# A change to a kernel

A Trainium2 kernel in raw Bass. Each change is traced through the code before it is run; then its result is given, and at the end why.

## The inputs

From the reference program:

~~~python
kernel_name = 'mk_adaln_ffn_d2_seqx_r8_590d56'
~~~

The reference program's inputs, by name, type and shape:

~~~text
x: float32 [16, 128, 256]
cond_2048: float32 [16, 256]
L0_cond_Wq: float32 [128, 128]
L0_cond_Wo: float32 [128, 128]
L0_ffn_lut: float32 [16]
L0_ffn_gate_idx: int32 [688, 256]
L0_ffn_up_idx: int32 [688, 256]
L0_ffn_down_idx: int32 [256, 688]
L1_cond_W_emb: float32 [256, 512]
L1_cond_b_emb: float32 [512]
L1_cond_g_norm: float32 [256]
L1_cond_W_qkv: float32 [256, 768]
L1_cond_g_q: float32 [16]
L1_cond_g_k: float32 [16]
L1_cond_W_out: float32 [256, 256]
L1_ffn_Wr: float32 [256, 4]
L1_ffn_br: float32 [4]
L1_ffn_Wg: float32 [4, 256, 1024]
L1_ffn_Wu: float32 [4, 256, 1024]
L1_ffn_Wd: float32 [4, 1024, 256]
~~~

## The kernel

This version passes the check below. Parts that the changes do not touch are left out, as marked.

~~~python
from contextlib import ExitStack
import numpy as np
import concourse.bass as bass
from concourse import mybir
F32 = mybir.dt.float32
BF16 = mybir.dt.bfloat16
I32 = mybir.dt.int32
ALU = mybir.AluOpType
ACT = mybir.ActivationFunctionType
AX = mybir.AxisListType
P = 128
B, D, T = 16, 128, 256
KT = T // P
# ... lines 14 to 16 left out
INTER = 688
MT = -(-INTER // P)
MLAST = INTER - (MT - 1) * P
# ... lines 20 to 25 left out
CH = 512
TPC = CH // P
SLOTS = TOK // P + E - 1
ROW = 2 * T + 1
REST = ROW - T
NEG = 1e30
PBITS = P.bit_length() - 1
MUP = 64
GCOLS = KT * MT * P
UCOLS = KT * (MT - 1) * P
LG = 8
LPC = 512 // (2 * LG)
LCOLS = LPC * LG
LUSED = GCOLS + UCOLS + MT * T
LCH = -(-LUSED // LCOLS)
WCOLS = LCH * LCOLS
LHOT = LPC * P
C_ID, C_TRI, C_EV, C_SEL = 0, P, 2 * P, 2 * P + 1
HS = 32
# ... lines 45 to 54 left out
C_N = C_BV + B
def constants():
    c = np.zeros((P, C_N), np.float32)
    p = np.arange(P)
    c[:, C_ID:C_ID + P] = np.eye(P)
    c[:, C_TRI:C_TRI + P] = p[:, None] < p[None, :]
    r = p % 64
    c[:, C_SEL:C_SEL + HS] = p[:, None] % HS == np.arange(HS)
    c[:, C_EV] = (r == ROW_MAX) | (r == ROW_MAX_LOW) | (r == ROW_ABSENT)
    c[:, C_ROWS:C_ROWS + SLOTS] = np.arange(SLOTS)
    c[:, C_V] = p % LUT
    c[:, C_G:C_G + LG] = p[:, None] // LUT == np.arange(LG)
    c[:, C_R:C_R + P] = np.arange(P)
    c[:, C_T] = p
    c[:, C_BV:C_BV + B] = P * (np.arange(B) - B)
    return c
def program(nc, x, cond, condT, consts, wqT, woT, lut, idx_all, w_emb, b_emb, g_norm, w_qkv, g_q, g_k,
            w_out, w_outT, w_r, b_r, w_all, out, tok_x, tok_r, idx_low):
    with ExitStack() as ctx:
# ... lines 74 to 78 left out
        cst = sb("cst", [P, C_N])
        ident = cst[:, C_ID:C_ID + P]
        identb = sb("identb", [P, P], BF16)
        ones = sb("ones", [P, P])
        ck = sb("ck", [P, KT, B])
        rows = sb("rows", [P, B, ROW])
        HALF = E * KT * FF
        arena = sb("arena", [P, 3 * HALF])
        at = [0]
        def f32(*shape):
            n = int(np.prod(shape))
            v = arena[:, at[0]:at[0] + n]
            at[0] += n
            return v
        def bf(*shape):
            n = int(np.prod(shape)) // 2
            v = arena[:, at[0]:at[0] + n].bitcast(BF16)
            at[0] += n
            return v
        w_parts = arena[:].bitcast(BF16).rearrange("p (k h c) -> p k h c", k=3, h=2)
        (wg_hi, wg_lo), (wu_hi, wu_lo), (wd_hi, wd_lo) = ([w_parts[:, k, h, :] for h in range(2)] for k in range(3))
        SUB = HALF // B
        by_matrix = w_all.rearrange("p (k c) -> p k c", k=3)
        xall = f32(B, T).rearrange("p (b t) -> p b t", b=B)
        mk = f32(2, T).rearrange("p (b t) -> p b t", b=2)
        present = bf(2, T).rearrange("p (b t) -> p b t", b=2)
        at_c = at[0]
        c_hi = bf(KT, TOK).rearrange("p (k t) -> p k t", k=KT)
        c_lo = bf(KT, TOK).rearrange("p (k t) -> p k t", k=KT)
        at_w0 = at[0]
        w0t = bf(2, WCOLS).rearrange("p (h c) -> p h c", h=2)
        w0_hi, w0_lo = w0t[:, 0, :], w0t[:, 1, :]
        idx = arena[:, at_w0:at_w0 + WCOLS].bitcast(I32)
        idxb = arena[:, at_c:at_c + WCOLS // 2].bitcast(BF16)
        at_lookup = at[0]
        spread = bf(2, LHOT).rearrange("p (a c) -> p a c", a=2)
        hot = bf(2, LHOT).rearrange("p (a c) -> p a c", a=2)
# ... lines 116 to 131 stand in the diff
        def part(shape, dt=F32):
            n = int(np.prod(shape[1:])) * (1 if dt == F32 else 2) // (1 if dt == F32 else 4)
            v = small[:, small_at[0]:small_at[0] + n]
            small_at[0] += n
            assert small_at[0] <= SMALL
            if dt != F32:
                v = v.bitcast(dt)
            names = "abcd"[:len(shape) - 1]
            if len(names) == 1:
                return v
            return v.rearrange(f"p ({' '.join(names)}) -> p {' '.join(names)}", **dict(zip(names, shape[1:])))
        wq1 = sb("wq1", [P, P])
        sel = sb("sel", [P, 2, 2, 2, 16, 4], BF16)
        ph = sb("ph", [P, T], BF16)
        pl = sb("pl", [P, T], BF16)
        wo1 = sb("wo1", [P, P])
        lutc = sb("lutc", [P, 2])
        lutw = sb("lutw", [P, 2, LG], BF16)
        nbig = sb("nbig", [P, KT, B])
        xs = part([P, 2, T])
        xm = part([P, 2, T])
        minus_row = sb("minus_row", [P, P], BF16)
        qs = part([P, 2, PAIRS * T], BF16)
        ks = part([P, 2, PAIRS * T], BF16)
        nmax = sb("nmax", [P, PAIRS, 2, KT])
        mcol = part([P, KT, PAIRS, P], BF16)
# ... lines 158 to 162 left out
        rden = sb("rden", [P, 2 * T // HS])
        cT = wst[:, 2, FF - 2 * T:FF - T]
        c_out = wst[:, 2, FF - T:FF]
        sil = wst[:, 0, :].rearrange("p (n t) -> p n t", n=2)
        hf = wst[:, 1, :].rearrange("p (n t) -> p n t", n=2)
# ... lines 168 to 173 left out
        wqkv = sb("wqkv", [P, KT, 3 * T])
# ... lines 175 to 202 left out
        wz = sb("wz", [P, 1])
# ... lines 204 to 211 left out
        cnt = sb("cnt", [P, E], I32)
        ntile = sb("ntile", [P, E])
        first = sb("first", [P, E])
        place = sb("place", [P, B, E])
        slotf = sb("slotf", [P, B])
        slot = sb("slot", [P, B], I32)
        tef = sb("tef", [P, SLOTS])
        te = sb("te", [P, SLOTS], I32)
        pad = wst[0:1, 2, 0:REST]
        within = sb("within", [P, B], I32)
        tile_of = sb("tile_of", [P, B], I32)
        bsel = sb("bsel", [P, B, 2, SLOTS], BF16)
        tokn = sb("tokn", [P, SLOTS], I32)
        small_at[0] = 0
        turned_odd = part([P, FF])
        xin = part([P, 2, T])
        xres = part([P, 2, REST])
        asel = part([P, B, P], BF16)
        eq = part([P, B, SLOTS])
        gs, hh = probs[:, 0, :], probs[:, 1, :]
        hT = [b.bitcast(BF16).rearrange("p (a f t) -> p a f t", a=2, f=FT) for b in (probs[:, 2, :], turned_odd)]
        h_high, h_low = (part([P, FF], BF16) for n in range(2))
        xT_hi, xT_lo = (probs[:, 3, n * T:(n + 1) * T].bitcast(BF16).rearrange("p (n t) -> p n t", n=2) for n in range(2))
        yo = probs[:, 3, 512:1024].rearrange("p (n t) -> p n t", n=2)
        S = {}
# ... lines 237 to 247 stand in the diff
            "wst00", "wst10", "wst01", "wst11", "wsh0", "wsh1", "wsl0", "wsl1", "wdh0", "wdh1", "wdt0", "wdt1", "wdl",
            "rv", "r", "rx", "rp", "te", "slot", "rows", "asel", "bsel", "inv", "tokn",
            "xld0", "xld1", "res0", "res1", "tT", "th", "tl", "gu", "gs", "uu", "hm", "hr", "hs", "turned_high0", "turned_high1", "turned_low0", "turned_low1", "y", "yo", "so0", "so1")
        def unless_first(engine, semaphore, count):
            if not (isinstance(count, int) and count <= 0):
                engine.wait_ge(semaphore, count)
        def hot_rows(c):
            return idx_low[:, bass.ds(c * LHOT, LHOT)].unsqueeze(1).broadcast_to([LG, LUT, LHOT])
        block = ctx.enter_context(nc.Block())
        LAST = B - 1
        U = B // 2
        @block.sync
        def _(sp):
            def load_x(b, par):
                sp.dma_start(xs[:, par, :], x[bass.ds(b, 1)].rearrange("b d t -> d (b t)")).then_inc(S[f"xs{par}"], 16)
            def load_mask(b, par):
                if not (isinstance(b, int) and b < 2):
                    sp.wait_ge(S["present"], b - 1)
                sp.dma_start(mk[:, par, :], cond[bass.ds(b, 1), :].broadcast_to([P, T])).then_inc(S[f"mk{par}"], 16)
            sp.dma_start(xall[:, 0:2], x[0:2].rearrange("b d t -> d b t")).then_inc(S["x"], 16)
            load_mask(0, 0)
            sp.dma_start(wq1[:], wqT).then_inc(S["wq"], 16)
            sp.dma_start(cst[:], consts).then_inc(S["cst"], 16)
            load_mask(1, 1)
            sp.dma_start(idx, idx_all.rearrange("g (v c) -> (g v) c", v=LUT)).then_inc(S["idx"], 16)
            sp.dma_start(xall[:, 2:4], x[2:4].rearrange("b d t -> d b t")).then_inc(S["x_mid"], 16)
            load_mask(2, 0)
            load_mask(3, 1)
            sp.dma_start(wo1[:], woT).then_inc(S["wo1"], 16)
            sp.dma_start(xall[:, 4:B], x[4:B].rearrange("b d t -> d b t")).then_inc(S["x_rest"], 16)
# ... lines 278 to 289 left out
            sp.wait_ge(S["pad"], 32)
# ... lines 291 to 299 left out
            sp.wait_ge(S["x1"], B)
            def keep_tokens(b):
                sp.wait_ge(S["te3"], b + 1)
                sp.dma_start(tok_x[bass.ds(b * P, P), :], rows[:, bass.ds(b, 1), 0:T].rearrange("p b t -> p (b t)")
                             ).then_inc(S["kept"], 16)
# ... lines 305 to 312 left out
            sp.dma_start(tok_r[0:TOK, 0:T].rearrange("(b p) t -> p b t", p=P), rows[:, :, T:2 * T]).then_inc(S["keep"], 16)
# ... lines 314 to 322 left out
            sp.wait_ge(S["rows"], 1)
            sp.dma_start(tok_r[0:TOK, T:REST].rearrange("(b p) t -> p b t", p=P), rows[:, :, 2 * T:ROW], allow_slow_non_contiguous=True).then_inc(S["wkept"], 16)
# ... lines 325 to 333 left out
        def _(pool):
            nc.gpsimd.memset(ones[:], 1.0).then_inc(S["ones"], 1)
            nc.gpsimd.memset(wz[:], 0.0).then_inc(S["ones"], 1)
            nc.gpsimd.memset(pad, 0.0).then_inc(S["ones"], 1)
            def context_parts(b):
# ... lines 339 to 341 left out
                nc.gpsimd.tensor_tensor(c_hi[:, :, o], c32, wz[:].unsqueeze(2).broadcast_to([P, KT, P]), ALU.add
                                        ).then_inc(S["ch"], 1)
                pool.wait_ge(S["ch"], b + 1)
                nc.gpsimd.tensor_tensor(c_lo[:, :, o], c32, c_hi[:, :, o], ALU.subtract).then_inc(S["cl"], 1)
            def projected(b, par, half):
# ... lines 347 to 349 left out
                nc.gpsimd.tensor_copy(present[:, par, :], mk[:, par, :]).then_inc(S["present"], 1)
            def body(i, par, half, before=True, after=True):
# ... lines 352 to 361 left out
            nc.gpsimd.memset(vu[:], 1.0).then_inc(S["ones"], 1)
            nc.gpsimd.memset(weps[:], EPS).then_inc(S["eps"], 1)
            pool.wait_ge(S["idx"], 16)
            nc.gpsimd.tensor_copy(idxb, idx).then_inc(S["idxc"], 1)
            pool.wait_ge(S["idxc"], 1)
            pool.dma_start(idx_low.rearrange("g (v c) -> (g v) c", v=LUT), idxb).then_inc(S["idxs"], 16)
            pool.wait_ge(S["x_mid"], 16)
            pool.wait_ge(S["pq"], 2)
            projected(2, 0, 1)
            pool.wait_ge(S["idxs"], 16)
            for c in range(2):
                pool.dma_start(spread[:, c, :], hot_rows(c)).then_inc(S[f"hot_first{c}"], 16)
            body(1, 1, 1, before=False)
            pool.wait_ge(S["x_rest"], 16)
            body(2, 0, 2)
            with pool.Fori(1, U - 2) as u:
                body(2 * u + 1, 1, u + 1)
                body(2 * u + 2, 0, u + 2)
            body(LAST - 2, 1, U - 1)
            for dst, src in ((wemb[:], w_emb.rearrange("(k p) n -> p k n", p=P)), (bemb[:], b_emb), (gnorm[:], g_norm),
# ... lines 382 to 385 left out
                pool.dma_start(dst, src).then_inc(S["small3"], 16)
            pool.dma_start(wqkv[:], w_qkv.rearrange("(k p) n -> p k n", p=P)).then_inc(S["wqkv"], 16)
            body(LAST - 1, 0, 0, after=False)
            body(LAST, 1, 0, after=False)
            context_parts(LAST - 1)
            context_parts(LAST)
            pool.wait_ge(S["ones"], 4)
            pool.dma_start(tok_x[TOK:TOK + 1, :], pad[:, 0:T]).then_inc(S["pad"], 16)
            pool.dma_start(tok_r[TOK:TOK + 1, :], pad).then_inc(S["pad"], 16)
            pool.wait_ge(S["lmm"], LCH)
            for n in range(2):
                o = slice(n * HALF // 2, (n + 1) * HALF // 2)
                pool.dma_start(wd_hi[:, o], by_matrix[:, 2, o]).then_inc(S[f"wdh{n}"], 16)
            pool.wait_ge(S["x1"], B)
# ... lines 400 to 418 left out
                                        bass.IndirectOffsetOnAxis(ap=tokn[:, j:j + 1], axis=0)).then_inc(S[f"res{j % 2}"], 16)
            def scatter_out(j):
                pool.wait_ge(S["yo"], j + 1)
                pool.indirect_dma_start(out, bass.IndirectOffsetOnAxis(ap=tokn[:, j:j + 1], axis=0),
                                        yo[:, j % 2, :], None, bounds_check=TOK - 1,
                                        oob_is_err=False).then_inc(S[f"so{j % 2}"], 16)
            pool.wait_ge(S["pad"], 32)
            pool.wait_ge(S["kept"], 16 * B)
            pool.wait_ge(S["tokn"], 1)
            gather_in(0)
            gather_in(1)
            pool.wait_ge(S["keep"], 16)
            pool.wait_ge(S["wkept"], 16)
            gather_rest(0)
            for j in range(SLOTS):
                if j + 2 < SLOTS:
                    gather_in(j + 2)
                if j >= 1:
                    scatter_out(j - 1)
                if j + 1 < SLOTS:
                    gather_rest(j + 1)
            scatter_out(SLOTS - 1)
            for j in range(2):
                pool.wait_ge(S[f"so{j}"], 16 * ((SLOTS - j + 1) // 2))
        @block.scalar
        def _(act):
# ... lines 445 to 451 stand in the diff
            def high(b):
                act.wait_ge(S["pp"], b + 1)
                unless_first(act, S["pq"], 2 * b)
                nc.scalar.copy(ph[:], PA[:, 0:T]).then_inc(S["ph"], 1)
            def stacks(b, par, h):
                o = slice(h * 512, (h + 1) * 512)
                act.wait_ge(S["pq"], 2 * b + h + 1)
                if not (isinstance(b, int) and b < 2):
                    act.wait_ge(S["st"], 8 * (b - 2) + 4 + 4 * h)
                both = PA[:].rearrange("p (n k t) -> p n k t", n=2, k=2)
                nc.scalar.copy(qs[:, par, o].rearrange("p (n t) -> p n t", n=2), both[:, :, 0, :]).then_inc(S["k3"], 1)
                nc.scalar.activation(ks[:, par, o].rearrange("p (n t) -> p n t", n=2), both[:, :, 1, :], ACT.Identity,
                                     bias=cst[:, C_EV:C_EV + 1]).then_inc(S["k3"], 1)
            def values(b, par):
                act.wait_ge(S["v"], b + 1)
                if not (isinstance(b, int) and b < 2):
                    act.wait_ge(S["ctx"], b - 1)
                nc.scalar.copy(vu[:, par, :, :, 0:DK0], PD[:, 0:T].rearrange("p (k h d) -> p k h d", k=KT, h=H0)
                               ).then_inc(S["vu"], 1)
            def exps(b, c, s):
                unless_first(act, S["ctx"], b)
                act.wait_ge(S["st"], 8 * b + 2 * c + (1 - s) + 1)
                o = slice(s * 512, (s + 1) * 512)
                nc.scalar.activation(probs[:, c, o], PC[:, o], ACT.Exp, scale=SCALE0).then_inc(S["ex"], 1)
            def context_out(b):
# ... lines 477 to 483 left out
            def load_hot(c, par):
                act.wait_ge(S["onehot"], c - 1)
# ... lines 486 to 490 left out
            act.wait_ge(S["ones"], 4)
            def body(i, par, before=True, after=True, first=False):
# ... lines 493 to 515 left out
            body(1, 1, before=False)
            load_hot(2, 0)
            body(2, 0, first=True)
            with act.Fori(1, U - 1) as u:
                body(2 * u + 1, 1)
                body(2 * u + 2, 0)
            body(LAST, 1, after=False)
# ... lines 523 to 530 left out
            def sum_squares(b):
                act.wait_ge(S["x1"], b + 1)
                unless_first(act, S["ssq"], b)
                fixed()
                nc.scalar.activation(sqx[:].unsqueeze(1), rows[:, bass.ds(b, 1), T:2 * T], ACT.Square,
                                     scale=T ** -0.5, accum_out=ssq[:, bass.ds(b, 1)]).then_inc(S["ssq"], 1)
            def gated(c, m):
                k = MT * c + m
                act.wait_ge(S["g"], k + 1)
                unless_first(act, S["hf"], k - 1)
                nc.scalar.activation(sil[hidden_rows(m), m % 2, :],
                                     PA[0:P if m < MT - 1 else MLAST, (m % 2) * 512:(m % 2 + 1) * 512], ACT.Silu).then_inc(S["sil"], 1)
            def rounded(c, m):
                k = MT * c + m
                act.wait_ge(S["hf"], k + 1)
                unless_first(act, S["dn"], k + 1 - MT)
                nc.scalar.copy(h_hi[hidden_rows(m), m, :], hf[hidden_rows(m), m % 2, :]).then_inc(S["hh"], 1)
            def gate_chunk(c, between):
                for m in range(MT):
                    gated(c, m)
                    if c == TOK // CH - 1 and m == MT - 1:
# ... lines 552 to 554 left out
            def scaled(b):
                unless_first(act, S["xt3"], b)
                fixed()
                nc.scalar.activation(xr.unsqueeze(1), rows[:, bass.ds(b, 1), T:2 * T], ACT.Copy, scale=rstd[:, bass.ds(b, 1)]
# ... lines 559 to 585 left out
            def exps1(b, par, c):
# ... lines 587 to 589 left out
                nc.scalar.activation(probs[:, 2 * par + c, :], PA[:], ACT.Exp, scale=DK1 ** -0.5, bias=gb[:]
# ... lines 591 to 595 left out
            def result(b):
                act.wait_ge(S["t3"], b + 1)
                fixed()
                nc.scalar.copy(rows[:, bass.ds(b, 1), 0:T], PD[:, 512:512 + T].unsqueeze(1)).then_inc(S["te3"], 1)
# ... lines 600 to 602 left out
            def meanwhile2(m):
                if m == 2:
                    totals(1)
                if m == MT - 1:
# ... lines 607 to 630 left out
            for m in range(2, MT):
# ... lines 632 to 638 left out
            def seeds(b):
# ... lines 640 to 643 left out
                nc.scalar.activation(rs[:], rs[:], ACT.Exp, scale=-0.5).then_inc(S["seed"], 1)
            def row_seeds():
                o = slice(B // 2, B)
# ... lines 647 to 649 left out
                nc.scalar.activation(rstd[:, o], rstd[:, o], ACT.Exp, scale=-0.5).then_inc(S["row_seed"], 1)
# ... lines 651 to 687 left out
            nc.scalar.activation(ex[:], ex[:], ACT.Exp).then_inc(S["rx"], 1)
# ... lines 689 to 695 left out
            def rounded(j, par, half):
# ... lines 697 to 700 left out
                nc.scalar.copy(h_high, hh).then_inc(S["hr"], 1)
# ... lines 702 to 716 left out
        def _(pe):
            mm = nc.tensor.matmul
            pe.wait_ge(S["sel"], 5)
            pe.wait_ge(S["minus_row"], 2)
            pe.wait_ge(S["cst"], 16)
            pe.wait_ge(S["init"], 2)
            pe.wait_ge(S["wq"], 16)
            def project(b, par):
                pe.wait_ge(S["xm"], b + 1)
                unless_first(pe, S["k3"], 4 * b)
                mm(PA[:, 0:T], wq1[:], xm[:, par, :], start=True, stop=True).then_inc(S["pp"], 1)
            def place(b, par, h):
                if h == 0:
                    pe.wait_ge(S["ph"], b + 1)
                    pe.wait_ge(S["pl"], b + 1)
                    pe.wait_ge(S["present"], b + 1)
                else:
                    pe.wait_ge(S["k3"], 4 * b + 2)
                def part(k, n, low):
                    r = slice((2 * h + n) * HS, (2 * h + n + 1) * HS)
                    return mm(PA[:, n * 512 + k * T:n * 512 + (k + 1) * T], sel[r, k, low].rearrange("p s d g -> p (s d g)"),
# ... lines 738 to 742 left out
                for n in range(2):
                    r = slice((2 * h + n) * HS, (2 * h + n) * HS + 1)
                    ins = mm(PA[:, n * 512 + T:n * 512 + 2 * T], minus_row[r, :], present[r, par, :],
                             start=False, stop=True)
                ins.then_inc(S["pq"], 1)
            def project_v(b, par, half):
                pe.wait_ge(S[f"xs{par}"], 16 * (half + 1))
                unless_first(pe, S["cq"], b)
                for kt in range(KT):
                    ins = mm(PD[:, kt * P:(kt + 1) * P], xs[:, par, kt * P:(kt + 1) * P], wq1[:], start=True, stop=True)
                ins.then_inc(S["v"], 1)
            def scores(b, par, c, s):
                pe.wait_ge(S["k3"], 4 * b + 2 * (c // 2) + 2)
                unless_first(pe, S["max"], 8 * b + 2 * c + s - 1)
                r = slice(64 * s, 64 * s + 64)
                for qt in range(KT):
                    ins = mm(PB[:, s * 512 + qt * T:s * 512 + (qt + 1) * T],
# ... lines 760 to 762 left out
            def scores_T(b, par, c, s):
# ... lines 764 to 766 left out
                r = slice(64 * s, 64 * s + 64)
                for n in range(2):
                    pr = 2 * pp + n
                    ins = mm(PC[:, s * 512 + n * T:s * 512 + (n + 1) * T],
# ... lines 771 to 773 left out
            def contexts(b, par, pp):
# ... lines 775 to 777 left out
                for kt in range(KT):
                    for h in range(GROUP):
                        s, n = h % 2, h // 2
                        o = s * 512 + n * T
                        ins = mm(PD[h * HS:(h + 1) * HS, pp * T:(pp + 1) * T], vu[:, par, kt, GROUP * pp + h, :],
# ... lines 783 to 785 left out
            def look_up(c, par, parts=range(4)):
                if 0 in parts:
                    pe.wait_ge(S["onehot"], c + 1)
# ... lines 789 to 792 left out
                for j in range(parts[0] * LPC // 4, (parts[-1] + 1) * LPC // 4):
                    ins = mm(bank[:, :, j * LG:(j + 1) * LG], hot[:, par, j * P:(j + 1) * P],
# ... lines 795 to 806 left out
            def outputs0(b):
                pe.wait_ge(S["ct"], b + 1)
                pe.wait_ge(S["vu"], min(b + 2, B) if isinstance(b, int) else b + 2)
                for qt in range(KT):
                    ins = mm(PD[:, T + qt * P:T + (qt + 1) * P], cT[:, qt * P:(qt + 1) * P], wo1[:], start=True, stop=True)
# ... lines 812 to 821 left out
            pe.wait_ge(S["init"], 2)
            max_rows(0)
            pe.wait_ge(S["ones"], 4)
            def body(i, par, half, before=True, after=True, first=False):
# ... lines 826 to 856 left out
            body(1, 1, 0, before=False)
            pe.wait_ge(S["lutw"], 2)
            pe.wait_ge(S["wo1"], 16)
            body(2, 0, 0, first=True)
            with pe.Fori(1, U - 1) as u:
                body(2 * u + 1, 1, u)
                body(2 * u + 2, 0, u)
            body(LAST, 1, U - 1, after=False)
            def norm_and_router():
                pe.wait_ge(S["small3"], 16 * 9)
                pe.wait_ge(S["ck"], 16)
                pe.wait_ge(S["ex"], 8 * B)
                for m in range(4):
                    for kt in range(KT):
                        ins = mm(PC[:, m * B:(m + 1) * B], wemb[:, kt, m * P:(m + 1) * P], ck[:, kt, :],
# ... lines 872 to 874 left out
                for m in range(KT):
                    for kt in range(KT):
                        ins = mm(PC[:, 512 + m * E:512 + (m + 1) * E], w2T[:, kt, m * P:(m + 1) * P], wr[:, kt, :],
                                 start=(kt == 0), stop=(kt == KT - 1))
                ins.then_inc(S["w2r"], 1)
            def half(c, m, which, bank, done):
# ... lines 881 to 886 left out
                    pe.wait_ge(S["max"], 8 * B)
                unless_first(pe, S["hf"], MT * c + m - 1)
                tok = slice(c * CH, (c + 1) * CH)
                k = 0
                for kt in range(KT):
                    for w, v in ((w0_hi, c_hi), (w0_hi, c_lo), (w0_lo, c_hi)):
                        ins = mm(bank[:, (m % 2) * 512:(m % 2 + 1) * 512], w0(w, which, kt, m), v[:, kt, tok],
                                 start=(k == 0), stop=(k == 3 * KT - 1))
                        k += 1
                ins.then_inc(S[done], 1)
            def gate(c, m):
                half(c, m, 0, PA, "g")
            def up(c, m):
                half(c, m, 1, PB, "u")
            def gate_up(c, m):
                gate(c, m)
                if m < MT - 1:
                    up(c, m)
            def down(c, m):
                r = hidden_rows(m)
                pe.wait_ge(S["hl"], MT * c + m + 1)
                if m == 0 and c == 0:
                    pe.wait_ge(S["gcol"], 4)
                    pe.wait_ge(S["w2"], 1)
                    pe.wait_ge(S["w0"], LCH)
                for t in range(TPC):
# ... lines 913 to 921 stand in the diff
                down(c - 1, MT - 1)
                between(0)
                for m in range(1, MT):
                    gate_up(c, m)
                    down(c, m - 1)
                    between(m)
            def turn_x(b, bank=PB):
                pe.wait_ge(S["xr"], b + 1)
                unless_first(pe, S["v1"], b - 1 if bank is PB else b)
                for kt in range(KT):
                    ins = pe.transpose(bank[:, 768 + kt * P:768 + (kt + 1) * P], xr[:, kt * P:(kt + 1) * P], ident)
                ins.then_inc(S["xt3"], 1)
            def queries_keys(b, bank=PB):
                pe.wait_ge(S["xnT"], 2 * b + 2)
                unless_first(pe, S["qkn"], 2 * b)
                for kt in range(KT):
                    ins = mm(bank[:, 0:512], xnT[:, kt, :], wqkv[:, kt, 0:512], start=(kt == 0), stop=(kt == KT - 1))
                ins.then_inc(S["qkv"], 1)
            def values1(b, bank=PB):
                pe.wait_ge(S["xnT"], 2 * b + 2)
                unless_first(pe, S["v1"], b)
                for kt in range(KT):
                    ins = mm(bank[:, 512:512 + T], xnT[:, kt, :], wqkv[:, kt, 512:768], start=(kt == 0), stop=(kt == KT - 1))
                ins.then_inc(S["qkv"], 1)
            def turned(c):
                for s in range(2):
# ... lines 948 to 966 left out
            down(0, 0)
            for m in range(3, MT):
                gate_up(0, m)
                down(0, m - 2)
            down(0, MT - 2)
            def meanwhile3(m):
                if m == 0:
                    pe.wait_ge(S["c"], B)
                    pe.wait_ge(S["w2"], 1)
                    pe.wait_ge(S["wqkv"], 16)
# ... lines 977 to 995 left out
            def scores1(b, c):
# ... lines 997 to 999 left out
                for s in range(2):
                    r = slice(64 * s, 64 * s + 64)
                    for n in range(4):
                        pr = 4 * c + n
                        ins = mm(PA[:, s * 512 + n * P:s * 512 + (n + 1) * P], kT[r, pr * P:(pr + 1) * P],
                                 qT[r, pr * P:(pr + 1) * P], start=True, stop=True)
                ins.then_inc(S["s3"], 1)
            def contexts1(b, par):
# ... lines 1008 to 1010 left out
                for c in range(2):
                    for s in range(2):
                        for n in range(GROUP):
                            o = s * 512 + n * P
                            ins = mm(PD[n * HS:(n + 1) * HS, (2 * s + c) * P:(2 * s + c + 1) * P],
                                     v1[:, par, 8 * c + 2 * n + s, :], probs[:, 2 * par + c, o:o + P], start=True, stop=True)
                ins.then_inc(S["c3"], 1)
            def outputs(b):
# ... lines 1019 to 1021 left out
                for kt in range(KT):
                    ins = mm(PD[:, 512:512 + T + E], oT[:, kt, :], w2[:, kt, :], start=(kt == 0), stop=(kt == KT - 1))
# ... lines 1024 to 1038 left out
            pe.wait_ge(S["hf"], MT * (TOK // CH))
            queries_keys(1)
            down(TOK // CH - 1, MT - 1)
            pe.wait_ge(S["wdh0"], 16)
            for n in range(6):
                mm(PA[:, 0:512], identb[:], wd_hi[:, 0:512], start=True, stop=True)
            pe.wait_ge(S["x1"], B)
# ... lines 1046 to 1056 left out
            mm(PA[:, 0:B * E], cst[:, C_TRI:C_TRI + P], flat, start=True, stop=True)
            mm(PB[:, 0:B * E], ones[:], flat, start=True, stop=True).then_inc(S["rp"], 1)
            pe.wait_ge(S["bsel"], 2)
            for b in range(B):
                if b % (B // 2) == 0:
                    pe.wait_ge(S["asel"], 2 * b // B + 1)
                ins = mm(PC[:, 0:2 * SLOTS], asel[:, b, :], bsel[:, b].rearrange("p a j -> p (a j)"), start=(b == 0), stop=(b == B - 1))
# ... lines 1064 to 1074 left out
            def gate_up(j, par, e, bank, w_hi, w_lo, free, done):
                pe.wait_ge(S["tl"], j + 1)
                unless_first(pe, S[free], j)
                for n in range(2):
                    k = 0
                    for kt in range(KT):
                        o = bass.ds(e * (KT * FF) + (kt * FF + n * 512), 512)
                        xo = slice(kt * P, (kt + 1) * P)
                        for v, w in ((xT_hi, w_hi), (xT_hi, w_lo), (xT_lo, w_hi)):
                            ins = mm(bank[:, n * 512:(n + 1) * 512], v[:, par, xo], w[:, o], start=(k == 0), stop=(k == 3 * KT - 1))
                            k += 1
                ins.then_inc(S[done], 1)
            def down(j, half, par, e):
# ... lines 1088 to 1091 left out
                for f in range(FT):
                    o = bass.ds(e * (FT * T) + f * T, T)
                    for a, w in ((0, wd_hi), (0, wd_lo), (1, wd_hi)):
                        ins = mm(PD[:, 512:512 + T], hT[par][:, a, f, :], w[:, o], start=(k == 0), stop=(k == 3 * FT - 1))
# ... lines 1096 to 1099 left out
            def tile(j, half, par, more=True):
# ... lines 1101 to 1104 left out
                down(j - 1, half + par - 1, 1 - par, expert_of(j - 1))
# ... lines 1106 to 1116 left out
            down(SLOTS - 1, (SLOTS - 1) // 2, (SLOTS - 1) % 2, expert_of(SLOTS - 1))
        @block.vector
        def _(dve):
            v = nc.vector
            v.memset(sel[:], 0.0).then_inc(S["sel"], 1)
            v.memset(minus_row[:], 0.0).then_inc(S["minus_row"], 1)
            dve.wait_ge(S["minus_row"], 1)
            v.memset(minus_row[:, ROW_ABSENT::64], -1.0).then_inc(S["minus_row"], 1)
            v.memset(mcol, 0.0).then_inc(S["init"], 1)
            dve.wait_ge(S["cst"], 16)
            dve.wait_ge(S["sel"], 1)
            one = cst[:, C_SEL:C_SEL + HS].rearrange("p (s d) -> p s d", s=2)
            two = one.unsqueeze(3).broadcast_to([P, 2, 16, 2])
            v.tensor_copy(sel[:, 0, 0, :, :, 0:2], two).then_inc(S["sel"], 1)
            v.tensor_copy(sel[:, 0, 1, :, :, 2], one).then_inc(S["sel"], 1)
            v.tensor_copy(sel[:, 1, 0, :, :, 0:3:2], two).then_inc(S["sel"], 1)
            v.tensor_copy(sel[:, 1, 1, :, :, 1], one).then_inc(S["sel"], 1)
            v.tensor_copy(identb[:], ident).then_inc(S["init"], 1)
            dve.wait_ge(S["ck"], 16)
            v.tensor_scalar(nbig[:], ck[:], -NEG, None, ALU.mult).then_inc(S["kprep"], 1)
            def table():
                dve.wait_ge(S["lut"], 16)
                v.tensor_copy(lutw[:, 0, 0:1], lutc[:, 0:1]).then_inc(S["lutl"], 1)
                dve.wait_ge(S["lutl"], 1)
                v.tensor_tensor(lutc[:, 1:2], lutc[:, 0:1], lutw[:, 0, 0:1], ALU.subtract).then_inc(S["lutl"], 1)
                dve.wait_ge(S["lutl"], 2)
                for h in range(2):
                    v.tensor_scalar(lutw[:, h, :], cst[:, C_G:C_G + LG], lutc[:, h:h + 1], None, ALU.mult
                                    ).then_inc(S["lutw"], 1)
            def one_hot(c, par, half):
# ... lines 1147 to 1151 left out
                v.tensor_scalar(hot[:, par, :], spread[:, par, :], cst[:, C_V:C_V + 1], None, ALU.is_equal).then_inc(S["onehot"], 1)
            def low(b):
                dve.wait_ge(S["ph"], b + 1)
                unless_first(dve, S["pq"], 2 * b)
                v.tensor_tensor(pl[:], PA[:, 0:T], ph[:], ALU.subtract).then_inc(S["pl"], 1)
# ... lines 1157 to 1162 left out
            def max_columns(b):
# ... lines 1164 to 1171 left out
                v.tensor_tensor(cols[:, :, :, :, ROW_MAX_LOW], nmax[:], cols[:, :, :, :, ROW_MAX], ALU.subtract).then_inc(S["mc"], 1)
# ... lines 1173 to 1175 left out
            def normalise(b, step):
# ... lines 1177 to 1179 left out
                elif step == 1:
                    dve.wait_ge(S["cq"], b + 1)
                    v.reciprocal(rden[:], cq.rearrange("p (n d) -> p n d", d=HS)[:, :, DK0]).then_inc(S["rd"], 1)
                elif step == 2:
                    dve.wait_ge(S["rd"], b + 1)
                    v.tensor_tensor(cn.rearrange("p (n s d) -> p s n d", s=2, d=DK0),
                                    cq.rearrange("p (s n d) -> p s n d", s=2, d=HS)[:, :, :, 0:DK0],
                                    rden[:].rearrange("p (s n) -> p s n", s=2).unsqueeze(3).broadcast_to([P, 2, T // HS, DK0]),
# ... lines 1188 to 1192 left out
            def body(i, par, half, before=True, after=True):
# ... lines 1194 to 1203 left out
                    low(i + 1)
                maximum(i, 1, 0)
                maximum(i, 1, 1)
                maximum(i, 2, 0)
                maximum(i, 2, 1)
                maximum(i, 3, 0)
                max_columns(i)
                if not before:
                    one_hot(0, 0, 0)
                one_hot(i, par, half)
                add_max(i, par)
            dve.wait_ge(S["kprep"], 1)
            low(0)
            low(1)
            for n in range(7):
                maximum(0, n // 2, n % 2)
            max_columns(0)
            add_max(0, 0)
            table()
            body(1, 1, 0, before=False)
            body(2, 0, 1)
            with dve.Fori(1, U - 1) as u:
                body(2 * u + 1, 1, u)
                body(2 * u + 2, 0, u + 1)
            body(LAST, 1, U - 1, after=False)
# ... lines 1229 to 1234 stand in the diff
                                ).then_inc(S["w2a"], 1)
                v.tensor_tensor(w2T[:, kt, kt * P:(kt + 1) * P], w2T[:, kt, kt * P:(kt + 1) * P], ident, ALU.add
                                ).then_inc(S["w2a"], 1)
            v.tensor_tensor(gg[:], gqk[:, 0], gqk[:, 1], ALU.mult).then_inc(S["gg"], 1)
            dve.wait_ge(S["gg"], 1)
            v.tensor_reduce(gb[:], gg[:], AX.X, ALU.max, apply_absolute_value=True).then_inc(S["gmx"], 1)
            dve.wait_ge(S["gmx"], 1)
            v.tensor_scalar(gb[:], gb[:], -(DK1 ** 0.5), None, ALU.mult).then_inc(S["gb"], 1)
            for n in range(4):
                normalise(LAST, n)
            def modulation():
                dve.wait_ge(S["emb"], 1)
                for kt in range(KT):
                    v.tensor_scalar(gcol[:, kt, :], PC[:, kt * B:(kt + 1) * B], bemb[:, kt:kt + 1], 1.0, ALU.add, ALU.add
                                    ).then_inc(S["gcol"], 1)
                    v.tensor_scalar(scol[:, kt, :], PC[:, (KT + kt) * B:(KT + kt + 1) * B], bemb[:, KT + kt:KT + kt + 1], None,
                                    ALU.add).then_inc(S["gcol"], 1)
                dve.wait_ge(S["w2r"], 1)
                v.tensor_copy(w2[:, :, T:T + E], PC[:, 512:512 + KT * E].rearrange("p (k e) -> p k e", k=KT)).then_inc(S["w2"], 1)
                dve.wait_ge(S["gcol"], 4)
                for kt in range(KT):
                    v.tensor_scalar(gcol[:, kt, :], gcol[:, kt, :], gnorm[:, kt:kt + 1], None, ALU.mult).then_inc(S["gcol"], 1)
                dve.wait_ge(S["gcol"], 6)
            def hidden(c, m):
                r, k = hidden_rows(m), MT * c + m
                dve.wait_ge(S["sil"], k + 1)
                if m < MT - 1:
                    dve.wait_ge(S["u"], (MT - 1) * c + m + 1)
                unless_first(dve, S["hl"], k - 1)
                bank = PB if m < MT - 1 else PA
                v.tensor_tensor(hf[r, m % 2, :], bank[r, (m % 2) * 512:(m % 2 + 1) * 512], sil[r, m % 2, :],
                                ALU.mult).then_inc(S["hf"], 1)
# ... lines 1267 to 1273 stand in the diff
                v.tensor_tensor(rows[:, o, T:2 * T], PC[:, t * T:(t + 2) * T].rearrange("p (b t) -> p b t", b=2),
                                xall[:, o, :], ALU.add).then_inc(S["x1"], 2)
            def hidden_chunk(c, between):
                for m in range(MT):
                    hidden(c, m)
                    if m == 0 and c > 0:
                        new_rows(c - 1, 0)
                    remainder(c, m)
                    if m == 0 and c > 0:
                        new_rows(c - 1, 2)
                    between(m)
            def guess(y, x):
                return v.tensor_scalar(y.bitcast(I32), x.bitcast(I32), 1, None, ALU.arith_shift_right)
            def guess_end(y):
                return v.tensor_scalar(y.bitcast(I32), y.bitcast(I32), -1.0, float(RSQRT), ALU.mult, ALU.add)
            def square(t, y):
                return v.scalar_tensor_tensor(out=t, in0=y, scalar=-0.5, in1=y, op0=ALU.mult, op1=ALU.mult)
            def times(t, x):
                return v.tensor_tensor(t, t, x, ALU.mult)
            def better(y, t):
                return v.scalar_tensor_tensor(out=y, in0=t, scalar=1.5, in1=y, op0=ALU.add, op1=ALU.mult)
            HALVES = 2 + 3 * NEWTON
            def row_scales(h, steps):
                o = slice(h * B // 2, (h + 1) * B // 2)
                for k in steps:
                    if k == 0:
# ... lines 1300 to 1303 left out
                        continue
# ... lines 1305 to 1314 left out
            def refined_rows():
                o = slice(B // 2, B)
# ... lines 1317 to 1373 left out
            def low_parts(b):
                dve.wait_ge(S["h4"], 2 * b + 1)
                v.tensor_tensor(q4[:, :, 2:4, :], qk[:, 0].unsqueeze(2).broadcast_to([P, H1, 2, DK1]), q4[:, :, 0:2, :],
                                ALU.subtract).then_inc(S["l4"], 1)
                dve.wait_ge(S["h4"], 2 * b + 2)
                v.tensor_tensor(k4[:, :, 1::2, :], qk[:, 1].unsqueeze(2).broadcast_to([P, H1, 2, DK1]), k4[:, :, 0::2, :],
                                ALU.subtract).then_inc(S["l4"], 1)
# ... lines 1381 to 1400 left out
            def weight_low(u, n, par, half):
# ... lines 1402 to 1405 left out
                v.tensor_tensor(w_parts[:, n, 1, o], wst[:, n, par * SUB:(par + 1) * SUB], w_parts[:, n, 0, o], ALU.subtract
                                ).then_inc(S[f"wsl{n}"], 1)
            def down_low(*pieces):
                for q in pieces:
                    dve.wait_ge(S[f"wdh{2 * q // B}"], 16)
                    dve.wait_ge(S[f"wdt{q % 2}"], 16 * (q // 2) + 16)
                    o = slice(q * SUB, (q + 1) * SUB)
                    v.tensor_tensor(wd_lo[:, o], wst[:, 2, q % 2 * SUB:(q % 2 + 1) * SUB], wd_hi[:, o], ALU.subtract
# ... lines 1414 to 1476 left out
            new_rows(TOK // CH - 1, 0)
            new_rows(TOK // CH - 1, 2)
# ... lines 1479 to 1500 left out
            v.tensor_tensor(ex[:], lg[:], wide, ALU.subtract).then_inc(S["rx"], 1)
# ... lines 1502 to 1513 left out
            v.reciprocal(rows[:, :, 2 * T], es[:]).then_inc(S["rows"], 1)
            dve.wait_ge(S["rp"], 1)
            done(v.tensor_copy(tot[:], PB[:, 0:B * E].rearrange("p (b e) -> p e b", e=E)))
            for e in range(E):
                done(v.tensor_tensor_scan(run[:, e, :], ones[:, 0:B], tot[:, e, :], 0.0, ALU.mult, ALU.add))
# ... lines 1519 to 1524 left out
            done(v.tensor_tensor(place[:], run[:].rearrange("p e b -> p b e"), tot[:].rearrange("p e b -> p b e"), ALU.subtract))
# ... lines 1526 to 1533 left out
            done(v.tensor_tensor(eq, cst[:, C_ROWS:C_ROWS + SLOTS].unsqueeze(1).broadcast_to([P, B, SLOTS]),
                                 tile_of[:].unsqueeze(2).broadcast_to([P, B, SLOTS]), ALU.is_equal))
            v.tensor_tensor(bsel[:, :, 0, :], eq, cst[:, C_BV:C_BV + B].unsqueeze(2).broadcast_to([P, B, SLOTS]), ALU.mult
                            ).then_inc(S["bsel"], 1)
            v.tensor_scalar(bsel[:, :, 1, :], eq, cst[:, C_T:C_T + 1], None, ALU.mult).then_inc(S["bsel"], 1)
            for h in range(2):
                o = slice(h * B // 2, (h + 1) * B // 2)
                v.tensor_tensor(asel[:, o], cst[:, C_R:C_R + P].unsqueeze(1).broadcast_to([P, B // 2, P]),
                                within[:, o].unsqueeze(2).broadcast_to([P, B // 2, P]), ALU.is_equal).then_inc(S["asel"], 1)
            tiles = cst[:, C_ROWS:C_ROWS + SLOTS]
# ... lines 1544 to 1552 left out
            def x_low(j, par):
                dve.wait_ge(S["th"], j + 1)
                v.tensor_tensor(xT_lo[:, par, :], PD[:, 0:T], xT_hi[:, par, :], ALU.subtract).then_inc(S["tl"], 1)
            def hidden_rows_of(j):
# ... lines 1557 to 1560 left out
                v.tensor_tensor(hh, PB[:], gs, ALU.mult).then_inc(S["hm"], 1)
            def low_rows(j, par, half):
# ... lines 1563 to 1565 left out
                v.tensor_tensor(h_low, hh, h_high, ALU.subtract).then_inc(S["hs"], 1)
# ... lines 1567 to 1574 left out
                hidden_rows_of(j)
                if more:
                    x_low(j + 1, 1 - par)
                low_rows(j, par, after)
                if before:
                    result(j - 1, 1 - par, half, back)
            x_low(0, 0)
            tile(0, 0, 0, False, 0, before=False)
            tile(1, 1, 0, False, 1)
            tile(2, 0, 0, False, 1)
            with dve.Fori(1, (SLOTS - 2) // 2) as u:
                tile(2 * u + 1, 1, u, True, u + 1)
                tile(2 * u + 2, 0, u, True, u + 1)
            for j in range(SLOTS - 2 + (SLOTS % 2 == 0), SLOTS):
                tile(j, j % 2, (j - 1) // 2, True, (j + 1) // 2, j + 1 < SLOTS)
            result(SLOTS - 1, (SLOTS - 1) % 2, (SLOTS - 1) // 2, True)
def kernel(x, cond_2048, L0_cond_Wq, L0_cond_Wo, L0_ffn_lut, L0_ffn_gate_idx, L0_ffn_up_idx, L0_ffn_down_idx,
           L1_cond_W_emb, L1_cond_b_emb, L1_cond_g_norm, L1_cond_W_qkv, L1_cond_g_q, L1_cond_g_k, L1_cond_W_out,
           L1_ffn_Wr, L1_ffn_br, L1_ffn_Wg, L1_ffn_Wu, L1_ffn_Wd):
    import concourse.bacc as bacc
    from concourse.bass_utils import run_bass_kernel_spmd
    def by_rows(w):
        w = np.asarray(w)
        return w.reshape(-1, P, w.shape[-1]).transpose(1, 0, 2).reshape(P, -1)
    def columns(*parts):
        return by_rows(np.concatenate([np.asarray(p).T if p is not None else np.zeros((T, n), np.int32) for p, n in parts], axis=1))
# ... lines 1601 to 1607 stand in the diff
    arrays = {
        "x": x, "cond": cond_2048, "condT": np.asarray(cond_2048).T.reshape(KT, P, B).transpose(1, 0, 2),
        "consts": constants(), "wqT": np.asarray(L0_cond_Wq).T, "woT": np.asarray(L0_cond_Wo).T.reshape(2, GROUP, DK0, D).transpose(1, 0, 2, 3).reshape(D, D),
        "lut": np.tile(np.asarray(L0_ffn_lut), LG).reshape(P, 1),
        "idx_all": index.reshape(P, WCOLS // LG, LG).transpose(2, 1, 0).reshape(LG, WCOLS // LG * P),
        "w_emb": L1_cond_W_emb, "b_emb": np.asarray(L1_cond_b_emb).reshape(4, P).T,
        "g_norm": np.asarray(L1_cond_g_norm).reshape(KT, P).T, "w_qkv": L1_cond_W_qkv,
        "g_q": np.asarray(L1_cond_g_q).reshape(1, DK1), "g_k": np.asarray(L1_cond_g_k).reshape(1, DK1),
        "w_out": L1_cond_W_out, "w_outT": np.asarray(L1_cond_W_out).T, "w_r": L1_ffn_Wr,
        "b_r": np.asarray(L1_ffn_br).reshape(1, E),
        "w_all": np.concatenate([by_rows(np.asarray(L1_ffn_Wg).reshape(E * T, FF)),
                                 by_rows(np.asarray(L1_ffn_Wu).reshape(E * T, FF)),
                                 by_rows(np.asarray(L1_ffn_Wd).reshape(E * FF, T))], axis=1),
    }
    arrays = {f"in_{k}": np.ascontiguousarray(a) for k, a in arrays.items()}
    nc = bacc.Bacc("TRN2", target_bir_lowering=False, num_devices=1)
    args = [nc.dram_tensor(k, a.shape, mybir.dt.from_np(a.dtype), kind="ExternalInput").ap() for k, a in arrays.items()]
    out = nc.dram_tensor("out", (TOK, T), F32, kind="ExternalOutput").ap()
    tok_x = nc.dram_tensor("tok_x", (TOK + 1, T), F32, kind="Internal").ap()
    tok_r = nc.dram_tensor("tok_r", (TOK + 1, REST), F32, kind="Internal").ap()
    idx_low = nc.dram_tensor("idx_low", (LG, WCOLS // LG * P), BF16, kind="Internal").ap()
    program(nc, *args, out, tok_x, tok_r, idx_low)
    got = run_bass_kernel_spmd(nc, [arrays], core_ids=[0]).results[0]["out"]
    return got.reshape(B, D, T)
~~~

## The check

Each version is built for the chip and then run in the instruction-level simulator with its race detector on. The run must end, and the outputs must be finite and agree with the reference within bounds. A version can fail by a data race, a semaphore race, a deadlock, NaN or inf, wrong values, a read of memory that it has not written, or a refusal by the build. The simulator fills memory that was never written with NaN and refuses most reads of bytes that still belong to an earlier tile.

## Change 1, to the kernel above

~~~diff
--- before.py
+++ after.py
@@ -116,16 +116,17 @@
         at_hot = at[0]
         at[0] = at_lookup
         h_hi = bf(MT, CH).rearrange("p (m t) -> p m t", m=MT)
-        h_lo = bf(MT, CH).rearrange("p (m t) -> p m t", m=MT)
+        h_lo = bf(MT - 1, CH).rearrange("p (m t) -> p m t", m=MT - 1)
         assert at_hot <= 3 * HALF and at[0] <= 2 * HALF
         def w0(w, which, kt, m):
             o = (GCOLS + kt * (MT - 1) * P if which else kt * MT * P) + m * P
             return w[:, o:o + P]
         def hidden_rows(m):
             return slice(0, P) if m < MT - 1 else slice(MUP, MUP + MLAST)
-        def w0d(w, m):
+        def w0d(w, m, rows=None):
             o = GCOLS + UCOLS + m * T
-            return w[hidden_rows(m), o:o + T]
+            return w[rows or hidden_rows(m), o:o + T]
+        both_rows = slice(0, MUP + MLAST)
         SMALL = 5248
         small = sb("small", [P, SMALL])
         small_at = [0]
@@ -237,11 +238,11 @@
         def new(*names):
             for n in names:
                 S[n] = sem("s_" + n)
-        new("warm", "x", "x_mid", "x_rest", "mk0", "mk1", "present", "minus_row", "wo1", "cst", "ck", "wq", "lut", "small3", "wqkv", "idx", "idxc", "idxs", "hot0", "hot1", "hot_first0", "hot_first1", "pad", "keep", "kept", "wkept", "ones", "init", "sel", "kprep",
+        new("x", "x_mid", "x_rest", "mk0", "mk1", "present", "minus_row", "wo1", "cst", "ck", "wq", "lut", "small3", "wqkv", "idx", "idxc", "idxs", "hot0", "hot1", "hot_first0", "hot_first1", "pad", "keep", "kept", "wkept", "ones", "init", "sel", "kprep",
             "lutl", "lutw", "onehot", "lmm", "w0",
             "xm", "xs0", "xs1", "pp", "ph", "pl", "pq", "k3", "sa", "max", "mc", "mt", "q2", "st", "ex", "v", "vu", "ctx", "cq", "rd", "cn", "ct",
             "wo", "c", "ch", "cl",
-            "g", "sil", "u", "hf", "hh", "hl", "dn", "x1",
+            "gap", "g", "sil", "u", "hf", "hh", "hl", "dn", "x1",
             "w2a", "w2r", "w2", "emb", "gcol", "gg", "gb", "gmx",
             "ssq", "row_ln", "row_seed", "rstd", "nwx", "xr", "xt3", "xnT", "qkv", "sq", "mean", "ms", "nw", "ln", "seed", "eps", "qkn", "qg", "h4", "l4",
             "qT", "qTe", "kTe", "s3", "e3", "v1", "c3", "cq1", "rd3", "on", "oT", "t3", "te3", "lg",
@@ -445,7 +446,7 @@
             act.dma_start(ck[:], condT).then_inc(S["ck"], 16)
             act.dma_start(lutc[:, 0:1], lut).then_inc(S["lut"], 16)
             act.wait_ge(S["ones"], 2)
-            nc.scalar.activation(rden[:, 0:1], wz[:], ACT.Exp).then_inc(S["warm"], 1)
+            nc.scalar.activation(rden[:, 0:1], wz[:], ACT.Exp)
             def fixed():
                 act.wait_ge(S["cst"], 16)
             fixed()
@@ -913,9 +914,13 @@
                     if m == 0 and t % 2 == 0:
                         unless_first(pe, S["x1"], TPC * (c - 1) + t + 2)
                     o = PC[:, t * T:(t + 1) * T]
+                    if m == MT - 1:
+                        mm(o, h_hi[both_rows, m, t * P:(t + 1) * P], w0d(w0_hi, m, both_rows), start=False, stop=False)
+                        ins = mm(o, h_hi[r, m, t * P:(t + 1) * P], w0d(w0_lo, m), start=False, stop=(t % 2 == 1))
+                        continue
                     for k, (v, w) in enumerate(((h_hi, w0_hi), (h_hi, w0_lo), (h_lo, w0_hi))):
                         ins = mm(o, v[r, m, t * P:(t + 1) * P], w0d(w, m), start=(m == 0 and k == 0 and t % 2 == 0),
-                                 stop=(m == MT - 1 and k == 2 and t % 2 == 1))
+                                 stop=False)
                 ins.then_inc(S["dn"], 1)
             def chunk(c, between):
                 gate_up(c, 0)
@@ -1229,6 +1234,8 @@
             for n in range(4):
                 normalise(LAST - 1, n)
             one_hot(B, 0, U)
+            v.memset(h_hi[MUP // 2:MUP, MT - 1, :], 0.0).then_inc(S["gap"], 1)
+            dve.wait_ge(S["gap"], 1)
             dve.wait_ge(S["small3"], 16 * 9)
             for kt in range(KT):
                 v.tensor_tensor(w2[:, kt, kt * P:(kt + 1) * P], w2[:, kt, kt * P:(kt + 1) * P], ident, ALU.add
@@ -1267,7 +1274,8 @@
             def remainder(c, m):
                 r, k = hidden_rows(m), MT * c + m
                 dve.wait_ge(S["hh"], k + 1)
-                v.tensor_tensor(h_lo[r, m, :], hf[r, m % 2, :], h_hi[r, m, :], ALU.subtract).then_inc(S["hl"], 1)
+                out = h_lo[:, m, :] if m < MT - 1 else h_hi[0:MLAST, m, :]
+                v.tensor_tensor(out, hf[r, m % 2, :], h_hi[r, m, :], ALU.subtract).then_inc(S["hl"], 1)
             def new_rows(c, t):
                 dve.wait_ge(S["dn"], MT * c + MT)
                 o = slice(TPC * c + t, TPC * c + t + 2)
@@ -1601,7 +1609,7 @@
     body = INTER - MLAST
     g, u = np.asarray(L0_ffn_gate_idx), np.asarray(L0_ffn_up_idx)
     down = np.asarray(L0_ffn_down_idx).T
-    gap, rest = np.zeros((MUP, T), down.dtype), np.zeros((P - MUP - MLAST, T), down.dtype)
+    gap, rest = np.concatenate([down[body:], down[body:body + MUP - MLAST]]), np.zeros((P - MUP - MLAST, T), down.dtype)
     index = np.concatenate([columns((g[:body], 0), (g[body:], 0), (None, MUP - MLAST), (u[body:], 0), (None, P - MUP - MLAST)),
                             columns((u[:body], 0)), by_rows(np.concatenate([down[:body], gap, down[body:], rest]))],
                            axis=1).astype(down.dtype)
~~~

### Trace

1. The hunks in order.
 - `h_lo` shrinks from MT to MT-1 blocks, `w0d` takes optional rows, and `both_rows` is added.
 - Semaphore `warm` is dropped and `gap` added.
 - The ScalarE warm-up Exp into `rden[:, 0:1]` loses its increment.
 - `down` at m = MT-1 issues two matmuls per token tile instead of three, and `stop` changes.
 - A VectorE memset of `h_hi[32:64, MT-1, :]` with a wait on `gap` is added.
 - `remainder` at the last m writes `h_hi[0:MLAST, m, :]`.
 - The host's `gap` rows of the down index change from zeros to copies.

2. Constants: MT = 6, MLAST = 688 - 640 = 48, MUP = 64. So `hidden_rows(5)` is 64..111 and `both_rows` is 0..111. A slice object is always truthy, so `rows or hidden_rows(m)` picks the passed rows. On the host, `gap` has 48 + (64 - 48) = 64 rows; 640 + 64 + 48 + 16 = 768 = 6*128. Weight block 5 thus holds down[640:688] in rows 0..47, down[640:656] in rows 48..63, and down[640:688] in rows 64..111. All are valid indices, so the looked-up values are finite.

3. Arithmetic of the last block. The first matmul contracts 112 partitions: rows 0..47 give low(h)*w_hi, rows 48..63 must give 0, rows 64..111 give high(h)*w_hi. The second, on 64..111, gives high(h)*w_lo. These are the former three products. Both operands of each matmul share a start partition, 0 or 64, and K is at most 128. The sum matches.

4. Are rows 48..63 written before the read? `v.memset(h_hi[MUP // 2:MUP, MT - 1, :], 0.0)` covers 32..63. Rows 32..47 are later replaced by `remainder`, and rows 48..63 stay zero for all chunks. VectorE waits `gap` before going on, and PE reads only after `hl` >= 6c+6, which VectorE raises later. Rows 0..47 come from `remainder(c, 5)`, also before that count. No unwritten or NaN byte enters the product.

5. What does the memset overwrite? `h_hi` starts at `at_lookup`, where `spread` lies. Block 5 is at words 5*256 = 1280 to 1536. LPC = 32, LHOT = 4096, so `spread[:, 0]` is words 0..2047, `spread[:, 1]` runs to 4095, and `hot` starts at 4096. PE may still be reading `hot` for chunk 16, but the memset does not reach it. It lands in `spread[:, 0]` only.

6. Who still uses `spread[:, 0]`? LUSED = 1536 + 1280 + 1536 = 4352 and LCOLS = 256, so LCH = 17: chunks 0..16. Calls to `one_hot` are 0, then 1..15 in the bodies, then `one_hot(B, 0, U)`, the seventeenth and last. It reads `spread[:, 0]` directly before the memset. The DMA filling chunk 16 must have landed for that read; its wait is among the left-out lines of `one_hot`, unchanged. No later chunk exists to refill it.

7. Can the memset outrun the read of `one_hot(B)` on the same engine? No wait stands between them. The Trainium skill's VectorE page says an instruction whose output starts in another quadrant than the last output into the same memory is held until every earlier Vector instruction has finished. `hot` starts at partition 0 and the memset at 32, so it is held; the queue is FIFO as well. This write-after-read closes on the chip; a detector reading it more strictly is the residual risk.

8. Reuse across chunks. `remainder(c, 5)` now writes rows 0..47 of `h_hi` that `down(c-1, 5)` reads. Take c = 1: k = 11, it waits `hh` >= 12; `rounded(1, 5)` waited `dn` >= 12 - 6 = 6, which is the increment of `down(0, 5)`. For c = 3: k = 23, `dn` >= 18, the end of chunk 2. For c = 0 there is no earlier reader. The chain closes the overwrite for the new rows too. Against its own memset, the `gap` wait orders the write.

9. Is the new `remainder` operand form legal? Inputs `hf[64:112]` and `h_hi[64:112]` start in one quadrant; the output starts at 0 with the same 48 rows. ScalarE's `gated` already moves PA[0:48] to rows 64..111. Input and output rows are disjoint. For m < 5, `h_lo[:, m, :]` equals the former full rows, and index 5 of `h_lo` is never formed since `down` continues first.

10. PSUM flags and banks. For m = 0, t even, the first matmul has start true; t odd shares the bank with start false. In block 5 both matmuls have start false and accumulate; stop is true on the last one of the odd t. The `continue` leaves `ins` bound to the t = 3 matmul, so `dn` rises once. Could different row tiles collide in a bank? The 112-row matmul occupies all four row groups, including those of the 48-row one, so the two cannot be separate concurrent row tiles. The preceding blocks with K = 128 meet the 64-based one in the same manner.

11. The `warm` removal. No printed line waits on it, and the number of semaphores stays level with `gap`. The Exp still writes `rden[:, 0:1]`, later overwritten by `normalise` after `cq`. That path goes through ScalarE increments issued after the Exp on its strict FIFO queue. The increment served no visible wait, so its loss removes no order.

12. Later overwriting by layer-1 weights spans all partitions of the arena. The newly used rows are read by the same `down` calls and counted by the same `dn` and `x1` as rows 64..111. The host's `gap` rows of the down index are all read after `w0` >= LCH. The shorter `h_lo` only reduces the arena extent, so the assertion still holds.

13. Forecast: every new row has a writer, the zeros persist, the products agree and no wait cycle arises. The riskiest access is the memset over `spread[:, 0]`; it follows `one_hot(B, 0, U)` on the same queue and is held by the quadrant change, while `hot` begins at word 4096. A pass is expected.

Verdict before the run: it passes the check (chance of passing: 84 in 100).

### Result

The version failed with a data race.

~~~text
RaceCondition: Single-core race (core 0)
WRITE(arena) without proper synchronization with prior op READ(arena) which is DVE instruction #299, but this WRITE is only synchronized with DVE instructions through #297.
Prior Instruction I-6390 : DVE TensorScalarPtr wait:S[s_lmm]>=15 out=[dt.bfloat16@arena_set+34816:[[49152, 128], [1, 4096]]] in=[dt.bfloat16@arena_set+26624:[[49152, 128], [1, 4096]], dt.float32@cst_set+308:[[462, 128], [1, 1]]] op0=AluOpType.is_equal reverse0=False op1=AluOpType.bypass reverse1=False apply_transpose=False is_tensor_scalar_addr=False is_scalar_tensor_tensor=False is_tensor_tensor_scan=False negate_second_output=False  update:S[s_onehot]++1
Current Instruction I-6391 : DVE Memset out=[dt.uint32@arena_set+801024:[[24576, 32], [1, 256]]] mode=Const constant=0  update:S[s_gap]++1
~~~

## Trying a fix

Step 7 names this missing wait and leaves it as residual risk: I-6390, DVE #299, is `one_hot(B, 0, U)` reading `spread[:, 0]` at bfloat16 element 26624; I-6391 is the memset, synchronized only through #297. The repair must wait for the seventeenth `onehot` increment, `LCH`, before the memset writes there.

~~~diff
--- before.py
+++ after.py
@@ -1235,4 +1235,5 @@
                 normalise(LAST - 1, n)
             one_hot(B, 0, U)
+            dve.wait_ge(S["onehot"], LCH)
             v.memset(h_hi[MUP // 2:MUP, MT - 1, :], 0.0).then_inc(S["gap"], 1)
             dve.wait_ge(S["gap"], 1)
~~~

The calls for chunks 0 to 16 raise `onehot` once each, so `LCH` = 17 is reached only when the last read of `spread[:, 0]` has finished. The counted increment stands earlier on the same queue, so the wait cannot form a cycle. The existing `gap` wait orders the memset before `remainder`. What remains is a second fault behind the first, in the new rows or products, where the printed waits already give an order. Chance of passing: 88 in 100.

The patched version passed the check.

The pass confirms that a wait for the seventeenth `onehot` increment closes the reported race and that the checker finds no second fault behind it; the patched version was not run on a chip. The patch cures the fault and keeps the whole change. The try's "must" is too strict: any semaphore wait that covers the end of that read would order the memset. No other hunk was tested alone.

## Why change 1 failed

The rule that decides the case is the message's: an overlapping read and write by two VectorE instructions need proper synchronization, such as a wait or an explicit drain. Before the change, ScalarE's `rounded` wrote the layer-0 values of `h_hi` after waiting on `hf`, which VectorE raises after its last `one_hot`.

The Trainium skill's VectorE page describes a held instruction, presented as a model. `hot` starts in quadrant 0 and the memset output in quadrant 1, so by that page a chip would likely be unharmed (not run).

The trace in hindsight. Step 7 reached the exact pair and closed it wrongly. It wrote "No wait stands between them", then let "it is held; the queue is FIFO as well" close the hazard for a check that includes a race detector. The strict reading was called a "residual risk", and step 13 forecast a pass on it. The passing code already showed the discipline: `dve.wait_ge(S["minus_row"], 1)` stands between two VectorE writes to the same tile, and the change itself waits on `gap`. Nothing similar stood before the memset.

Step 11 is a different case. The later writer of `rden[:, 0:1]` is on VectorE, and the path that the step names runs through semaphore increments of ScalarE instructions issued after the Exp, not through queue order alone. The patched version also leaves the `warm` increment out, and it passes.

The numbers in steps 2, 5, 6 and 8 recount correctly.

To carry over. When an added VectorE instruction overlaps the bytes of an earlier VectorE instruction and one of the two writes them, look for a semaphore wait, direct or through another engine, that covers the earlier one's completion. Aliased views of one arena count as the same bytes. Neither the hold nor the order of the VectorE queue satisfied the race detector here.
